# A change to a kernel

A Trainium2 kernel in raw Bass. Each change is traced through the code before it is run; then its result is given, and at the end why.

## The inputs

From the reference program:

~~~python
kernel_name = 'mk_flamingo_gated_d1_seqx_r8_e6acc1'
~~~

The reference program's inputs, by name, type and shape:

~~~text
x: float32 [16, 56, 128]
ctx_1024: float32 [16, 1500, 128]
mask_BxS2_bf1: bool [16, 1500]
g_xattn: float32 [1]
g_ffn: float32 [1]
L0_xattn_ln1_s: float32 [128]
L0_xattn_ln1_b: float32 [128]
L0_xattn_lnc_s: float32 [128]
L0_xattn_lnc_b: float32 [128]
L0_xattn_Wq: float32 [128, 1024]
L0_xattn_Wkv: float32 [128, 2048]
L0_xattn_null_kv: float32 [2, 64]
L0_xattn_Wo: float32 [1024, 128]
L0_xattn_lno_s: float32 [128]
L0_xattn_lno_b: float32 [128]
L0_ffn_wr: float32 [128, 8]
L0_ffn_br: float32 [8]
L0_ffn_w1: float32 [8, 128, 512]
L0_ffn_b1: float32 [8, 512]
L0_ffn_w2: float32 [8, 512, 128]
L0_ffn_b2: float32 [8, 128]
~~~

## The kernel

This version passes the check below. Parts that the changes do not touch are left out, as marked.

~~~python
import concourse.bass as bass
from concourse import mybir
from contextlib import ExitStack
def gated_cross_attention_moe_kernel(nc, x, ctx, mask, cols, rows, Wq, Wkv, Wo, wr, w1, b1, w2, b2,
                                     ident_f32, ident_f16, out):
    fp32, fp16 = mybir.dt.float32, mybir.dt.float16
    ALU = mybir.AluOpType
    ACT = mybir.ActivationFunctionType
    AX = mybir.AxisListType.X
    B, NQ, D = x.shape
    NKEY = ctx.shape[1]
    INNER = Wq.shape[1]
    H = 16
    DH = INNER // H
    NP = H // 2
    E, _, F = w1.shape
    FC = F // 128
    NC = 12
    CK = NKEY // NC
    R = H * NQ
    HR = R // 2
    RT = R // 128
    KB = NKEY // 3
    NMX = 3 * RT
    TT = 2 * NQ
    NT = B // 2
    NTOK = B * NQ
    GT = NT // 2
    NG = 2
    GTOK = GT * TT
    HC = NC // 2
    PB = 4
    ATT_SCALE = float(H) ** -0.5
    W_SCALE = 64.0
    SHIFT = 10 * 0.6931471805599453
    MASKED = 60000.0
    MASK_BIAS = 1.0e37
    TP = CK + 1
    ctx_v = ctx.rearrange("b (p c) d -> b p c d", c=NC)
    x_v = x.rearrange("(t u) n d -> (u n) t d", u=2)
    out_v = out.rearrange("(t u) n d -> (u n) t d", u=2)
    r_dram = nc.dram_tensor("r_scratch", (2, R), fp32, kind="Internal").ap()
    es = ExitStack()
    with es:
        def sb(name, shape, dt=fp32):
            return es.enter_context(nc.sbuf_tensor(name, shape, dt))
        def sem(name):
            return es.enter_context(nc.semaphore(name))
        raw = sb("raw", [CK, 2, NC, D])
        zf = sb("zf", [CK, NC, D])
        zh = sb("zh", [CK, 2, NC, D], fp16)
        zl = sb("zl", [CK, 2, NC, D], fp16)
        zTh = sb("zTh", [D, 2, NKEY], fp16)
        zTl = sb("zTl", [D, 2, NKEY], fp16)
        qh = sb("qh", [D, 2, R], fp16)
        ql = sb("ql", [D, 2, R], fp16)
        PP = sb("PP", [128, 2, PB, R], fp16)
        Ph, Pl = PP[0:CK, 0], PP[0:CK, 1]
        mask_s = sb("mask_s", [CK, B, NC], mybir.dt.uint8)
        maskf = sb("maskf", [CK, B, NC])
# ... lines 61 to 77 left out
        mhalf = sb("mhalf", [128, NC])
# ... lines 79 to 90 left out
        idh = sb("idh", [128, 128], fp16)
        T = sb("T", [D, D])
# ... lines 93 to 102 left out
        M = early[:, 0:H * D].rearrange("p (h d) -> p h d", d=D)
        Wq_s = early[:, 0:INNER]
        Wkv_s = early[:, INNER:3 * INNER]
        NH = 2 * FC * GTOK
# ... lines 107 to 138 left out
        wl = sb("wl", [128, E, 2, F], fp16)
        moe = sb("moe", [TT, NT, D])
        b2s = sb("b2s", [TT, GT, D])
        S = es.enter_context(nc.psum_tensor("S", [128, 4, 512], fp32))
        A = es.enter_context(nc.psum_tensor("A", [128, 2, 512], fp32))
        X = es.enter_context(nc.psum_tensor("X", [128, 2, 512], fp32))
        Xh = X[:, :, :].bitcast(fp16)
        XT = [Xh[:, i, 0:HC * TP].rearrange("p (c k) -> p c k", k=TP) for i in range(2)]
        ld_x = sem("ld_x")
        ld_wq = sem("ld_wq")
        ld_wk = sem("ld_wk")
        ld_wv = sem("ld_wv")
        ld_wo = sem("ld_wo")
        ld_cols = sem("ld_cols")
# ... lines 153 to 190 left out
        sim_done = sem("sim_done")
        hi_done = sem("hi_done")
        e_done = sem("e_done")
        lo_done = sem("lo_done")
        pv_done = sem("pv_done")
        a_copied = sem("a_copied")
        zt_ready = sem("zt_ready")
        zth_copied = sem("zth_copied")
        ztl_copied = sem("ztl_copied")
        q_ready = sem("q_ready")
        qhi_done = sem("qhi_done")
        qlo_done = sem("qlo_done")
        null_done = sem("null_done")
        mx_ready = sem("mx_ready")
        mx_red = sem("mx_red")
# ... lines 206 to 214 left out
        split1_done = sem("split1_done")
        split2h_done = sem("split2h_done")
        split2_done = sem("split2_done")
# ... lines 218 to 220 left out
        y_done = sem("y_done")
# ... lines 222 to 242 left out
            def __init__(self, s, wait_ge):
                self.sem, self.wait_ge, self.base, self.n = s, wait_ge, 0, 0
            def wait(self):
                self.wait_ge(self.sem, self.base + self.n)
            def link(self, ins):
                ins.then_inc(self.sem, 1)
                self.n += 1
                self.wait()
        def waiter(eng, gate):
            def wait_ge(s, value):
                eng.wait_ge(s, value)
                if not isinstance(value, int):
                    eng.sem_inc(gate, 1)
            return wait_ge
        def ahead(b, c):
            return (b, c + 2) if c + 2 < NC else (b + 1, c + 2 - NC)
        Y_PE, Y_DVE, X1_DVE, XT_PE, XT_ACT = 9, 13, 22, 24, 29
        EXPERTS_SPLIT = {0: (0, 1), 1: (2, 3), B - 2: (4, 5), B - 1: (6, 7)}
        EXPERTS_LOADED = {0: (2, 3), 1: (4, 5), B - 2: (6, 7)}
        def flags(b):
            return dict(main=b >= 0, prep=b + 1 < B, znext=b + 2 < B, load=b + 3 < B,
                        tail=b >= 1, b_ge2=b >= 2, y=b >= 2 and b % 2 == 0, t0y=b >= 3 and b % 2 == 1,
                        prev=b >= 0, wexp=EXPERTS_SPLIT.get(b, ()), wload=EXPERTS_LOADED.get(b, ()),
                        group=b == B - 1)
        STEADY = [flags(4), flags(5)]
        for f_ in STEADY:
            f_["load"] = True
        def iterate(eng, body, last):
            for b in (-1, 0, 1):
                body(b, b % 2, flags(b))
            with eng.Fori(2, last - 1, 2) as i:
                body(i, 0, STEADY[0])
                body(i + 1, 1, STEADY[1])
            for b in range(last, B):
                body(b, b % 2, flags(b))
        block = es.enter_context(nc.Block())
        @block.sync
        def _(sp):
# ... lines 281 to 290 left out
            for dst, src in ((wr_s[:, :], wr), (b1_s[:, :], b1.rearrange("e (f p) -> (e f) p", p=128)),
                             (b2_s[:, :], b2)):
                sp.dma_start(dst, src).then_inc(ld_f, 16)
            def load_expert(e):
                if e >= 2:
                    sp.wait_ge(wsplit, e - 1)
                sp.dma_start(wst[:, e % 2, 0, :], w1[e]).then_inc(ld_we[e % 2], 16)
                sp.dma_start(wst[:, e % 2, 1, :].rearrange("p (f d) -> p f d", d=D),
                             w2[e].rearrange("(f p) d -> p f d", p=128)).then_inc(ld_we[e % 2], 16)
            load_expert(0)
            load_expert(1)
            wait_ge = waiter(sp, sp_gate)
            def move_null(n):
                wait_ge(null_done, 2 * n + 2)
                sp.dma_start(null7[:, :], nullrow[0:1, :].rearrange("o (r t) -> o r t", t=RT)).then_inc(null_in, 16)
            def body(b, p, f):
                if f["load"]:
                    wait_ge(zc_done, b + 2)
                    wait_ge(stats_done, b + 2)
                    sp.dma_start(raw[:, 1 - p], ctx_v[b + 3]).then_inc(ld_ctx[1 - p], 16)
                if f["tail"]:
                    wait_ge(a_copied, b)
                    if f["b_ge2"]:
                        wait_ge(r_done, b - 1)
                    sp.dma_start(S7[:, :], Af[0:1, :].rearrange("o (r t) -> o r t", t=RT)).then_inc(s7_in, 16)
                if f["tail"]:
                    wait_ge(r_done, b)
                    sp.dma_start(r_dram[0, :].rearrange("(r t) -> r t", t=RT), R7[:, :]).then_inc(r_out, 16)
                    wait_ge(r_out, 16 * b)
                    if f["b_ge2"]:
                        wait_ge(an_done, b - 1)
                    sp.dma_start(Rb[:, :], r_dram[0:1, :].partition_broadcast(128)).then_inc(rb_in, 16)
                if f["znext"]:
                    wait_ge(t7_done, b + 2)
                    move_null(b + 2)
                for e in f["wload"]:
                    load_expert(e)
            move_null(0)
            iterate(sp, body, B - 4)
            b = B
            sp.wait_ge(a_copied, b)
            sp.wait_ge(r_done, b - 1)
            sp.dma_start(S7[:, :], Af[0:1, :].rearrange("o (r t) -> o r t", t=RT)).then_inc(s7_in, 16)
            sp.wait_ge(r_done, b)
            sp.dma_start(r_dram[0, :].rearrange("(r t) -> r t", t=RT), R7[:, :]).then_inc(r_out, 16)
            sp.wait_ge(r_out, 16 * b)
            sp.wait_ge(an_done, b - 1)
# ... lines 338 to 343 left out
        def _(pool):
            wait_ge = waiter(pool, pool_gate)
            ch = Chain(pool_step, wait_ge)
            def ln_small(s, m, r, t1, t2, eps, done=None, gain=1.0):
                n = m.shape[1]
                ch.link(pool.tensor_tensor(t1, s[:, :, 1], s[:, :, 4], ALU.add))
                ch.link(pool.tensor_scalar(m, t1, 0.5, 0.0, ALU.mult, ALU.add))
                ch.link(pool.tensor_tensor(t1, s[:, :, 1], s[:, :, 4], ALU.subtract))
                ch.link(pool.tensor_tensor(t2, t1, t1, ALU.mult))
                ch.link(pool.tensor_scalar(t1, t2, D / 4.0, float(D) * eps, ALU.mult, ALU.add))
                ch.link(pool.tensor_tensor(t2, s[:, :, 2], s[:, :, 5], ALU.add))
                ch.link(pool.tensor_tensor(t2, t1, t2, ALU.add))
                ch.link(pool.tensor_scalar(t1, t2, gain / D, 0.0, ALU.mult, ALU.add))
                ins = pool.tensor_tensor(r, t1, mhalf[0:m.shape[0], 0:n], ALU.pow)
                ins.then_inc(done, 1) if done else ch.link(ins)
            def wide(v):
                return v.unsqueeze(2).broadcast_to([CK, NC, D])
            def znorm():
                ln_small(st[:, :, :], mu[:, :], rs[:, :], tmp1[:, :], tmp2[:, :], 1e-6)
            def centre(p):
                ins = pool.tensor_tensor(zf[:, :, :], raw[:, p], wide(mu[:, :]), ALU.subtract)
                ins.then_inc(zc_done, 1)
                return ins
            def scale():
                ch.link(pool.tensor_tensor(zf[:, :, :], zf[:, :, :], wide(rs[:, :]), ALU.mult))
            def split(n, p, c0, done, hi_done=None):
                cols = mcol[:, n, c0:c0 + HC] if isinstance(n, int) else \
                    mcol[:, :, :].rearrange("p b c -> p (b c)")[:, bass.ds(n * NC + c0, HC)]
                ch.link(pool.tensor_copy(zh[:, p, c0:c0 + HC, 0], cols))
                hi, lo, z = zh[:, p, c0:c0 + HC, 1:D], zl[:, p, c0:c0 + HC, 1:D], zf[:, c0:c0 + HC, 1:D]
                ins = pool.tensor_scalar(hi, z, 1.0, 0.0, ALU.mult, ALU.add)
                if hi_done:
                    ins.then_inc(hi_done, 1)
                    wait_ge(hi_done, n + 1)
                else:
                    ch.link(ins)
                pool.tensor_tensor(lo, z, hi, ALU.subtract).then_inc(done, 1)
            def normalise(u):
                ch.link(pool.tensor_tensor(An[:, :, :], Af[:, :].rearrange("d (h n) -> d h n", n=NQ),
                                           Rb[:, :].rearrange("d (h n) -> d h n", n=NQ), ALU.mult))
                ch.link(pool.tensor_scalar(Anh[:, :, u, :], An[:, :, :], 1.0, 0.0, ALU.mult, ALU.add))
                pool.tensor_tensor(Anl[:, :, u, :], An[:, :, :], Anh[:, :, u, :], ALU.subtract).then_inc(an_done, 1)
            def split_expert(e):
                w = wst[:, e % 2]
                pool.wait_ge(ld_we[e % 2], 32 * (e // 2 + 1))
                ch.link(pool.tensor_scalar(w, w, W_SCALE, 0.0, ALU.mult, ALU.add))
                ch.link(pool.tensor_scalar(wh[:, e], w, 1.0, 0.0, ALU.mult, ALU.add))
                pool.tensor_tensor(wl[:, e], w, wh[:, e], ALU.subtract).then_inc(wsplit, 1)
            pool.memset(mhalf[:, :], -0.5)
            pool.memset(zl[:, :, :, 0:1], 0.0)
            for e in range(E):
                pool.memset(erow[:, e:e + 1], float(e - E))
            ch.link(pool.memset(rowmask[:, :], 1.0 / W_SCALE))
            ch.link(pool.memset(rowmask[0:1, :], 0.0))
            ch.link(pool.memset(rowbias[:, :], 0.0))
            ch.link(pool.memset(rowbias[0:1, :], -1.0))
            pool.memset(T[0:1, :], 0.0).then_inc(const_ready, 1)
            def ln_tiles(i, eps, n, gain=1.0):
                pool.wait_ge(x8_stats, i + 1)
                ln_small(st8[:, 0:n, :], mu8[:, 0:n], rs8[:, 0:n], t81[:, 0:n], t82[:, 0:n], eps, x8_small, gain)
            e1, e2 = 1e-5, 1e-6
            ln_tiles(0, e1 * e2 / (1 + e2), NT, 1 + e2)
            pool.wait_ge(c0_var, 1)
            pool.tensor_tensor(rs[:, :], tmp1[:, :], mhalf[0:CK, 0:NC], ALU.pow).then_inc(c0_rs, 1)
            def halves(i, cs):
                pool.wait_ge(xt_copied, i + 1)
                ch.link(pool.tensor_scalar(xTh[:, cs], xT[:, cs], 1.0, 0.0, ALU.mult, ALU.add))
                pool.tensor_tensor(xTl[:, cs], xT[:, cs], xTh[:, cs], ALU.subtract).then_inc(xhl_done, 1)
            halves(0, slice(0, GTOK))
            halves(1, slice(GTOK, NTOK))
# ... lines 414 to 417 left out
            def body(b, p, f):
                if f["prep"] and f["main"]:
                    if f["tail"]:
                        wait_ge(pv_done, NC * b)
                        wait_ge(e_done, NC * b)
                    split(b + 1, 1 - p, HC, split2_done, split2h_done)
                    rows = mbias[:, b + 1, :] if isinstance(b, int) else \
                        mbias[:, :, :].rearrange("p b c -> p (b c)")[:, bass.ds((b + 1) * NC, NC)]
                    pool.tensor_copy(mb[:, 1 - p, :], rows).then_inc(mb_done, 1)
                if f["znext"]:
                    wait_ge(stats_done, b + 3)
                    znorm()
                    wait_ge(split2_done, b + 2)
                    centre(p)
                    wait_ge(zc_done, b + 3)
                    scale()
                    if f["main"]:
                        wait_ge(pv_done, NC * b + HC)
                    split(b + 2, p, 0, split1_done)
                if f["group"]:
                    ln_tiles(1, 1e-6, GT)
                    ln_tiles(2, 1e-5, GT)
                if f["tail"]:
                    wait_ge(rb_in, 16 * b)
                    if f["b_ge2"] and p == 1:
                        wait_ge(y_ready, b - 1)
                    normalise(1 - p)
                for e in f["wexp"]:
                    split_expert(e)
            LN_STEPS = 9
            PER = 1 + LN_STEPS + 1 + 2 + 2
# ... lines 449 to 471 left out
            def tiles(v):
                return v.unsqueeze(2).broadcast_to([TT, GT, D])
            def features(v):
                return v.unsqueeze(1).broadcast_to([TT, GT, D])
# ... lines 476 to 488 left out
        def _(act):
            act.dma_start(cols_s[:, :], cols).then_inc(ld_cols, 16)
            act.dma_start(idf[:, :], ident_f32).then_inc(ld_idf, 16)
            act.dma_start(idh[:, :], ident_f16).then_inc(ld_idh, 16)
            for s in range(6):
                dst = (WqT, WkT, WvT)[s // 2]
                act.wait_ge(wt_ready, s + 1)
                act.activation(dst[:, 4 * (s % 2):4 * (s % 2) + 4, :].rearrange("p t d -> p (t d)"),
                               X[:, s % 2, :], ACT.Copy,
                               scale=ATT_SCALE * W_SCALE if s < 2 else 1.0).then_inc(wt_copied, 1)
            def xt_copy(i, scale, bias):
                act.wait_ge(xt_ready, i + 1)
                act.activation(xT[:, (i % 2) * GTOK:(i % 2 + 1) * GTOK], (A[:, i] if i < 2 else X[:, 1])[:, 0:GTOK],
                               ACT.Identity, scale=scale, bias=bias).then_inc(xt_copied, 1)
# ... lines 503 to 505 left out
            for s in range(4):
                h0 = 8 * (s // 2) + s % 2
                act.wait_ge(g_ready, s + 1)
                act.activation(Gh[:, h0:h0 + 7:2, :], S[:, s, :].rearrange("p (t d) -> p t d", d=D),
                               ACT.Copy).then_inc(ghi_done, 1)
            def scores_of(c):
                return S[0:CK, 2 * (c % 2):2 * (c % 2) + 2, 0:HR]
            def exps(b, c, p):
                s = scores_of(c)
                act.wait_ge(sim_done, NC * b + c + 1)
                if not (isinstance(b, int) and NC * b + c < PB):
                    act.wait_ge(pv_done, NC * b + c + 1 - PB)
                if c == 0:
                    act.wait_ge(mb_done, b + 1)
                act.activation(s, s, ACT.Exp, bias=mb[:, p, c:c + 1]).then_inc(e_done, 1)
            def exps_hi(b, c):
                act.wait_ge(e_done, NC * b + c + 1)
                act.activation(Ph[:, c % PB, :].rearrange("p (a r) -> p a r", a=2), scores_of(c),
                               ACT.Copy).then_inc(hi_done, 1)
            def value_copy(k):
                h0 = 8 * (k // 2) + k % 2
                act.wait_ge(m_ready, k + 1)
                act.activation(M[:, h0:h0 + 7:2, :], A[:, k % 2, :].rearrange("p (t d) -> p t d", d=D),
                               ACT.Copy, scale=W_SCALE).then_inc(m_copied, 1)
            def zt_copy(nb, p, j):
                dst, done = ((zTh, zth_copied), (zTl, ztl_copied))[j % 2]
                c0 = HC * CK * (j // 2)
                act.wait_ge(zt_ready, 4 * nb + j + 1)
                act.activation(dst[:, p, c0:c0 + HC * CK].rearrange("p (c k) -> p c k", k=CK),
                               XT[j % 2][:, :, 0:CK], ACT.Copy).then_inc(done, 1)
            def queries(n, p, j):
                query_hi(n, p, j, X[:, j, 0:HR])
                if j == 0:
                    act.wait_ge(null_in, 16 * n)
                null_scores(j, X[0:1, j, 0:HR])
            def query_hi(n, p, j, bank):
                act.wait_ge(q_ready, 2 * n + j + 1)
                act.activation(qh[:, p, j * HR:(j + 1) * HR], bank, ACT.Identity,
                               scale=rowmask[:, 0:1], bias=rowbias[:, 0:1]).then_inc(qhi_done, 1)
            def null_scores(j, row):
                act.activation(nullrow[0:1, j * HR:(j + 1) * HR], row, ACT.Copy,
                               scale=-1.0 / W_SCALE).then_inc(null_done, 1)
            def body(b, p, f):
                nb, np_ = b + 1, 1 - p
                for c in range(NC):
                    exp_slot = (f["main"] and c + 2 < NC) or (f["prep"] and c + 2 >= NC)
                    shifts_early = c == 9 and f["prep"] and f["main"]
                    queries_early = c >= 10 and f["znext"] and f["main"] and (f["y"] or c == 11)
                    if c == 11 and not f["main"]:
                        queries(b + 2, p, 1)
                    if exp_slot:
                        exps(*ahead(b, c), p if c + 2 < NC else np_)
                    if shifts_early:
                        shifts(nb, np_)
                    if queries_early:
                        queries(b + 2, p, c - 10)
                    if exp_slot:
                        exps_hi(*ahead(b, c))
                    if c == 9 and not f["main"]:
                        shifts(nb, np_)
                    if c == 10 and not f["main"]:
                        act.wait_ge(nv_ready, 1)
                        act.activation(NVb[:, :], A[0:TT, 0, 0:D], ACT.Copy).then_inc(m_copied, 1)
                        act.wait_ge(b1_ready, 1)
                        act.activation(b1T[:, :], A[:, 1, 0:E * FC], ACT.Copy).then_inc(b1_copied, 1)
                    if c == 10 and f["znext"] and not queries_early:
                        queries(b + 2, p, 0)
                    if f["group"] and c == 9:
                        xt_copy(2, 1.0, 0.0)
            def shifts(nb, np_):
                act.wait_ge(mt_ready, nb + 1)
                act.activation(qh[0:1, np_, :].rearrange("o (r t) -> o r t", t=RT),
                               X[0:1, :, :].rearrange("o a r -> o (a r)")[:, 0:R]
                               .rearrange("o (t r) -> o r t", t=RT), ACT.Copy).then_inc(slot_done, 1)
                act.wait_ge(t7_done, nb + 1)
                act.activation(P07[:, np_, :], t7[:, :], ACT.Exp).then_inc(p0_done, 1)
            value_copy(0)
            for j in range(4):
                zt_copy(0, 0, j)
            for j in range(2):
                query_hi(0, 0, j, S[:, 2 + j, 0:HR])
            for j in range(2):
                null_scores(j, S[0:1, 2 + j, 0:HR])
            for k in range(1, 4):
                value_copy(k)
# ... lines 591 to 600 left out
            def hidden(g):
                n, f = divmod(g, FC)
                s = S[:, g % 4, 0:GTOK]
                act.wait_ge(h_ready, g + 1)
                act.activation(s, s, ACT.Gelu, scale=1.0 / W_SCALE,
                               bias=b1T[:, FC * (n % E) + f:FC * (n % E) + f + 1]).then_inc(gf_done, 1)
                act.wait_ge(gf_done, g + 1)
                if n >= 2:
                    act.wait_ge(ye_ready, GT * (n - 1))
                act.activation(gh[:, n % 2, f, :], s, ACT.Copy).then_inc(gh_done, 1)
            def one_hot_copy(g):
                act.wait_ge(ohT_ready, g + 1)
                act.activation(onehT[:, g * GT:(g + 1) * GT, :].rearrange("e t n -> e (t n)"), X[0:E, 1, 0:GTOK],
                               ACT.Copy).then_inc(ohT_copied, 1)
            def bias2_copy(g):
                act.wait_ge(b2_ready, g + 1)
                if g:
                    act.wait_ge(moe_fin, g)
                act.activation(b2s[:, :, :].rearrange("p t d -> p (t d)"), X[0:TT, 1, :],
                               ACT.Copy).then_inc(b2_copied, 1)
            for g in range(NG * E * FC):
                if g == 5:
# ... lines 623 to 633 left out
        def _(dve):
            ch = Chain(dve_step, dve.wait_ge)
            def stats(dst, src, n, done):
                for c in range(n):
                    ins = dve.bn_stats(dst[:, c, :], src[:, c, :])
                ins.then_inc(done, 1)
            def wide8(v, n=NT):
                return v.unsqueeze(2).broadcast_to([TT, n, D])
            def wide12(v):
                return v.unsqueeze(2).broadcast_to([CK, NC, D])
            def apply_norm(i, dst, src, n, done):
                dve.wait_ge(x8_small, i + 1)
                ch.link(dve.tensor_tensor(dst, src, wide8(mu8[:, 0:n], n), ALU.subtract))
                ins = dve.tensor_tensor(dst, dst, wide8(rs8[:, 0:n], n), ALU.mult)
                ch.link(ins) if done is None else ins.then_inc(done, 1)
            def build_t():
                dve.wait_ge(const_ready, 1)
                dve.wait_ge(ld_cols, 16)
                dve.wait_ge(ld_idf, 16)
                ch.link(dve.tensor_scalar(T[:, :], idf[:, :], lnc_s, None, ALU.mult))
                ch.link(dve.tensor_scalar(T[0:1, :], T[0:1, :], 0.0, lnc_s[0:1, :], ALU.mult, ALU.subtract))
                ch.link(dve.tensor_copy(T[:, 0:1], lnc_b))
                dve.tensor_copy(nvrep[:, :], nv_c.broadcast_to([128, TT])).then_inc(t_ready, 1)
            def mask_columns():
                dve.wait_ge(ld_m, 16)
                ch.link(dve.tensor_copy(maskf[:, :, :], mask_s[:, :, :]))
                ch.link(dve.tensor_scalar(mbias[:, :, :], maskf[:, :, :], 1.0, MASK_BIAS, ALU.subtract, ALU.mult))
                dve.tensor_scalar(mcol[:, :, :], maskf[:, :, :], 1.0 - MASKED, MASKED, ALU.mult,
                                  ALU.add).then_inc(mask_ready, 1)
            def g_low(s):
                h0 = 8 * (s // 2) + s % 2
                dve.wait_ge(ghi_done, s + 1)
                dve.tensor_tensor(Gl[:, h0:h0 + 7:2, :], S[:, s, :].rearrange("p (t d) -> p t d", d=D),
                                  Gh[:, h0:h0 + 7:2, :], ALU.subtract).then_inc(glo_done, 1)
            def halves():
                dve.wait_ge(xt_copied, 3)
                ch.link(dve.tensor_copy(xTh[:, 0:GTOK], xT[:, 0:GTOK]))
                dve.tensor_tensor(xTl[:, 0:GTOK], xT[:, 0:GTOK], xTh[:, 0:GTOK], ALU.subtract).then_inc(xhl_done, 1)
# ... lines 672 to 724 left out
            def tokens():
                ts = slice(0, GT)
                dve.wait_ge(x8_small, 3)
                ch.link(dve.tensor_tensor(xn[:, ts, :], x_s[:, ts, :], wide8(mu8[:, 0:GT], GT), ALU.subtract))
                dve.tensor_tensor(xn[:, ts, :], xn[:, ts, :], wide8(rs8[:, 0:GT], GT), ALU.mult).then_inc(xt_in, 1)
# ... lines 730 to 743 left out
            def sub(b, c):
                k = c % PB
                dve.wait_ge(hi_done, NC * b + c + 1)
                dve.tensor_tensor(Pl[:, k, :].rearrange("p (a r) -> p a r", a=2),
                                  S[0:CK, 2 * (c % 2):2 * (c % 2) + 2, 0:HR],
                                  Ph[:, k, :].rearrange("p (a r) -> p a r", a=2), ALU.subtract).then_inc(lo_done, 1)
            def reciprocals(b, p):
                dve.wait_ge(s7_in, 16 * (b + 1))
                dve.wait_ge(p0_done, b + 1)
                ch.link(dve.tensor_tensor(tot7[:, :], S7[:, :], P07[:, p, :], ALU.add))
                dve.reciprocal(R7[:, :], tot7[:, :]).then_inc(r_done, 1)
            def take_y(b, bank):
                dve.wait_ge(y_ready, b)
                dst = y_s[:, :, :].rearrange("p t d -> p (t d)")
                lo_ = (b - 2) * (D // 2)
                v = dst[:, lo_:lo_ + D] if isinstance(b, int) else dst[:, bass.ds(lo_, D)]
                dve.scalar_tensor_tensor(v, X[0:TT, bank, 0:D], 1.0 / W_SCALE, NVb[:, :], ALU.mult,
                                         ALU.add).then_inc(y_done, 2)
            def queries(n, p, j, banks=X):
                dve.wait_ge(null_done, 2 * n + j + 1)
                dve.scalar_tensor_tensor(ql[:, p, j * HR:(j + 1) * HR], banks[:, j, 0:HR], rowmask[:, 0:1],
                                         qh[:, p, j * HR:(j + 1) * HR], ALU.mult,
                                         ALU.subtract).then_inc(qlo_done, 1)
            def zt_copy(nb, p, j):
                dst, done = ((zTh, zth_copied), (zTl, ztl_copied))[j % 2]
                c0 = HC * CK * (j // 2)
                dve.wait_ge(zt_ready, 4 * nb + j + 1)
                dve.tensor_copy(dst[:, p, c0:c0 + HC * CK].rearrange("p (c k) -> p c k", k=CK),
                                XT[j % 2][:, :, 0:CK]).then_inc(done, 1)
            def a_copy(b, b_ge1):
                dve.wait_ge(pv_done, NC * b + NC)
                if b_ge1:
                    dve.wait_ge(an_done, b)
                dve.tensor_copy(Af[:, :].rearrange("d (a r) -> d a r", a=2), A[:, :, 0:HR]).then_inc(a_copied, 1)
            def context_stats(n, p, ks, ld_value):
                if ks[0] == 0:
                    dve.wait_ge(zc_done, n)
                    dve.wait_ge(ld_ctx[p], ld_value)
                for k in ks:
                    ins = dve.bn_stats(st[:, k, :], raw[:, p, k, :])
                if ks[-1] == NC - 1:
                    ins.then_inc(stats_done, 1)
            def reduce(nb, j):
                blk, t = divmod(j, RT)
                dve.wait_ge(mx_ready, NMX * nb + j + 1)
                dve.reduce_max(mx3[:, t, blk:blk + 1], X[:, j % 2, 0:KB], AX).then_inc(mx_red, 1)
            def body(b, p, f):
                nb, np_ = b + 1, 1 - p
                for c in range(NC):
# ... lines 793 to 815 left out
                    late = c == 10 and not f["y"]
                    if c >= 10 and f["znext"] and not late:
                        queries(b + 2, p, c - 10)
                    if c == 9 and f["load"]:
                        context_stats(b + 3, 1 - p, range(HC), 16 * ((b - p) // 2 + 2 + p) if isinstance(b, int)
                                      else (b - p) * 8 + 32 + 16 * p)
                    zts = f["main"] and f["prep"]
                    if c < 2 and zts:
                        zt_copy(nb, np_, 2 * c)
                        zt_copy(nb, np_, 2 * c + 1)
                    if (f["main"] and c + 2 < NC) or (f["prep"] and c + 2 >= NC):
                        sub(*ahead(b, c))
                    if f["znext"] and late:
                        queries(b + 2, p, c - 10)
                    if maxima and c < 8:
                        reduce(nb, j0 + 2)
                    if c < 2 and zts:
                        if f["znext"]:
                            context_stats(b + 2, p, range(HC + 3 * c, HC + 3 * c + 3), None)
                    if f["group"]:
                        if c == 0:
                            dve.wait_ge(y_done, NT)
                            stats(st8, y_s[:, 0:GT, :], GT, x8_stats)
                        if 2 <= c <= 4:
# ... lines 840 to 865 left out
            YB = [A[0:TT, 0, 0:D], A[0:TT, 1, 0:D], X[0:TT, 0, 0:D]]
            def gather(n, t):
                k, e = GT * n + t, n % E
                tile = (n // E) * GT + t
                dve.wait_ge(ye_ready, k + 1)
                if e == 0:
                    dve.tensor_scalar(moe[:, tile, :], YB[k % 3], onehs[:, tile, e:e + 1], None,
                                      ALU.mult).then_inc(ye_done, 1)
                else:
                    dve.wait_ge(ye_done, k - GT + 1)
                    dve.scalar_tensor_tensor(moe[:, tile, :], YB[k % 3], onehs[:, tile, e:e + 1], moe[:, tile, :],
                                             ALU.mult, ALU.add).then_inc(ye_done, 1)
            def low(g):
                n, f = divmod(g, FC)
                dve.wait_ge(gh_done, g + 1)
                dve.tensor_tensor(gl[n % 2][:, f, :], S[:, g % 4, 0:GTOK], gh[:, n % 2, f, :],
                                  ALU.subtract).then_inc(gl_done, 1)
            def finish(g):
                ts = slice(g * GT, (g + 1) * GT)
                dve.wait_ge(ye_done, GT * E * (g + 1))
                dve.wait_ge(b2_copied, g + 1)
                dve.tensor_tensor(moe[:, ts, :], moe[:, ts, :], b2s[:, :, :], ALU.add).then_inc(moe_fin, 1)
                dve.wait_ge(moe_fin, g + 1)
                dve.scalar_tensor_tensor(xn[:, ts, :], moe[:, ts, :], gates[:, 1:2], x_s[:, ts, :], ALU.mult,
                                         ALU.add).then_inc(fin_done, 1)
# ... lines 891 to 913 left out
        def _(pe):
# ... lines 915 to 934 left out
            def head_product(s, i, lhs, rhs, bank):
                h = 8 * (s // 2) + s % 2 + 2 * i
                r0 = DH * (h % 2)
                return mm(bank[:, i * D:(i + 1) * D], lhs[r0:r0 + DH, h // 2, :], rhs[r0:r0 + DH, h // 2, :],
                          start=True, stop=True)
            def transpose_tokens(i, t0, bank):
                pe.wait_ge(xt_in, i + 1)
                for t in range(GT):
                    ins = pe.transpose(bank[:, t * TT:(t + 1) * TT], xn[:, t0 + t, :], idf[0:TT, 0:TT])
                ins.then_inc(xt_ready, 1)
# ... lines 945 to 952 left out
            def value_step(k):
                if k < 16:
                    s, i = divmod(k, 4)
                    if i == 0:
                        pe.wait_ge(*((xt_copied, s + 1) if s < 2 else (m_copied, s - 1)))
                    ins = head_product(s, i, WvT, Wo_s, A[:, s % 2, :])
                    if i == 3:
                        ins.then_inc(m_ready, 1)
                elif k < 16 + NP:
                    t = k - 16
                    if t == 0:
                        pe.wait_ge(m_copied, 3)
                    ins = mm(A[0:TT, 0, 0:D], nvrep[:, :], Wo_s[:, t, :], start=(t == 0), stop=(t == NP - 1))
                    if t == NP - 1:
                        ins.then_inc(nv_ready, 1)
                else:
                    pe.wait_ge(ld_f, 16 * 4)
                    pe.wait_ge(m_copied, 4)
                    pe.transpose(A[:, 1, 0:E * FC], b1_s[:, :], idf[0:E * FC, 0:E * FC]).then_inc(b1_ready, 1)
            def sim(b, c, p):
                if c == 0:
                    pe.wait_ge(slot_done, b + 1)
                    pe.wait_ge(qlo_done, 2 * b + 2)
                    pe.wait_ge(zth_copied, 2 * b + 2)
                    pe.wait_ge(ztl_copied, 2 * b + 2)
                if not (isinstance(b, int) and NC * b + c < 2):
                    pe.wait_ge(lo_done, NC * b + c - 1)
                ks = slice(c * CK, (c + 1) * CK)
                for n, (z, q) in enumerate(((zTh, qh), (zTh, ql), (zTl, qh))):
                    for a in range(2):
                        ins = mm(S[0:CK, 2 * (c % 2) + a, 0:HR], z[:, p, ks], q[:, p, a * HR:(a + 1) * HR],
                                 start=(n == 0), stop=(n == 2))
                ins.then_inc(sim_done, 1)
            def pv(b, c, p, b_ge1, half):
                if c == 0 and half == 0:
                    if b_ge1:
                        pe.wait_ge(a_copied, b)
                    else:
                        pe.wait_ge(m_copied, 5)
                        pe.wait_ge(m_split, 1)
                        pe.wait_ge(b1_copied, 1)
                k, n = c % PB, 0
                if half == 0:
                    pe.wait_ge(hi_done, NC * b + c + 1)
                for z, q, a in ((zh, Ph, 0), (zh, Ph, 1), (zl, Ph, 0), (zl, Ph, 1), (zh, Pl, 0), (zh, Pl, 1)):
                    if n // 3 == half:
                        if n == 4:
                            pe.wait_ge(lo_done, NC * b + c + 1)
                        ins = mm(A[:, a, 0:HR], z[:, p, c, :], q[:, k, a * HR:(a + 1) * HR],
                                 start=(c == 0 and n < 2), stop=(c == NC - 1 and n >= 4))
                    n += 1
                if half == 1:
                    ins.then_inc(pv_done, 1)
            def zt(nb, p, j):
                z = (zh, zl)[j % 2]
                for i in range(HC):
                    ins = pe.transpose(XT[j % 2][:, i, 0:CK], z[:, p, HC * (j // 2) + i, :], idh[0:CK, 0:CK])
                ins.then_inc(zt_ready, 1)
            def queries(n, p, j, n_ge1, banks=X):
                if n_ge1 and j == 0:
                    pe.wait_ge(slot_done, n)
                xh, xl = (v[:, n * NQ:(n + 1) * NQ] if isinstance(n, int) else v[:, bass.ds(n * NQ, NQ)]
                          for v in (xTh, xTl))
                for i in range(H // 2):
                    h = j * (H // 2) + i
                    o = banks[:, j, i * NQ:(i + 1) * NQ]
                    mm(o, Gh[:, h, :], xh, start=True, stop=False)
                    mm(o, Gh[:, h, :], xl, start=False, stop=False)
                    ins = mm(o, Gl[:, h, :], xh, start=False, stop=True)
                ins.then_inc(q_ready, 1)
            def aux(b, p, c, part, f):
                nb, np_ = b + 1, 1 - p
                if c == 0 and part < 2 and f["main"]:
                    pe.wait_ge(qlo_done, 2 * nb + 1 + part)
                    if part == 0:
                        if f["t0y"]:
                            pe.wait_ge(y_done, b - 1)
                        pe.wait_ge(split1_done, nb + 1)
                    zt(nb, np_, part)
                if c == 1 and part < 2 and f["main"]:
                    pe.wait_ge((split2h_done, split2_done)[part], nb + 1)
                    pe.wait_ge((zth_copied, ztl_copied)[part], 2 * nb + 1)
                    zt(nb, np_, 2 + part)
                if 2 <= c <= 8:
                    j = 3 * (c - 2) + part
                    blk, t = divmod(j, RT)
                    if j < 2:
                        pe.wait_ge((zth_copied, ztl_copied)[j], 2 * nb + 2)
                        if not f["main"]:
                            pe.wait_ge(qhi_done, 2)
                    else:
                        pe.wait_ge(mx_red, NMX * nb + j - 1)
                    mm(X[:, j % 2, 0:KB], qh[:, np_, t:R:RT], zTh[:, np_, blk * KB:(blk + 1) * KB],
                       start=True, stop=True).then_inc(mx_ready, 1)
                    if not f["main"] and j % 2:
                        value_step(4 + j // 2)
                if c == 9 and not f["main"] and part == 1:
                    value_step(14)
                    value_step(15)
                if c == 9 and part == 2:
                    pe.wait_ge(mneg_done, nb + 1)
                    for t in range(RT):
                        ins = mm(X[0:1, t // 4, (t % 4) * 128:(t % 4 + 1) * 128], mneg[:, t:t + 1], idh[:, :],
                                 start=True, stop=True)
                    ins.then_inc(mt_ready, 1)
                    if not f["main"]:
                        for k in range(16, 17 + NP):
                            value_step(k)
                if c == 10 and part >= 1 and f["znext"]:
                    queries(b + 2, p, part - 1, True)
            def project(b, bank):
                pe.wait_ge(an_done, b)
                for h in range(H):
                    ah, al = (v[:, h, :, :].rearrange("d u n -> d (u n)") for v in (Anh, Anl))
                    y = X[0:TT, bank, 0:D]
                    mm(y, ah, Mh[:, h, :], start=(h == 0), stop=False)
                    mm(y, ah, Ml[:, h, :], start=False, stop=False)
                    ins = mm(y, al, Mh[:, h, :], start=False, stop=(h == H - 1))
                ins.then_inc(y_ready, 2)
            def body(b, p, f):
                for c in range(NC):
                    scores = f["main"] if c + 2 < NC else f["prep"]
                    if c == 10 and f["main"]:
                        pv(b, c, p, f["tail"], 0)
                        pv(b, c, p, f["tail"], 1)
                    experts = f["group"] and c == NC - 1
                    if experts:
                        route(0)
                        pv(b, c, p, f["tail"], 0)
                        up(0)
                        up(1)
                        pv(b, c, p, f["tail"], 1)
                    if scores:
                        sim(*ahead(b, c), p if c + 2 < NC else 1 - p)
                    for part in range(3):
                        if f["prep"]:
                            aux(b, p, c, part, f)
                        if f["main"] and c != 10 and not experts and part < 2:
                            pv(b, c, p, f["tail"], part)
                    if f["group"] and c == 9:
                        transpose_tokens(1, 0, X[:, 1])
                    if experts:
                        up(2)
                        up(3)
                    if c == NC - 1 and f["y"]:
                        if f["znext"]:
                            pe.wait_ge(qlo_done, 2 * b + 5)
                        else:
                            pe.wait_ge(slot_done, b + 2)
                        project(b, 0)
            def route(g):
                pe.wait_ge(xt_copied, g + 3)
                for t in range(GT):
                    tile = g * GT + t
                    ins = mm(X[0:TT, 1, t * E:(t + 1) * E], xT[:, tile * TT:(tile + 1) * TT], wr_s[:, :],
                             start=True, stop=True)
                ins.then_inc(sc_ready, 1)
            def one_hot(g):
                pe.wait_ge(oneh_done, g + 1)
                for t in range(GT):
                    ins = pe.transpose(X[0:E, 1, t * TT:(t + 1) * TT], oneh[:, g * GT + t, :], idf[0:TT, 0:TT])
                ins.then_inc(ohT_ready, 1)
            def bias2(g):
                pe.wait_ge(ohT_copied, g + 1)
                for t in range(GT):
                    ins = mm(X[0:TT, 1, t * D:(t + 1) * D], onehT[:, g * GT + t, :], b2_s[:, :],
                             start=True, stop=True)
                ins.then_inc(b2_ready, 1)
# ... lines 1121 to 1135 left out
            YB = [A[0:TT, 0, 0:D], A[0:TT, 1, 0:D], X[0:TT, 0, 0:D]]
# ... lines 1137 to 1152 left out
            pe.wait_ge(ld_wo, 16)
            for k in range(4):
                value_step(k)
            pe.wait_ge(ld_idh, 16)
            pe.wait_ge(split1_done, 1)
            pe.wait_ge(wt_copied, 6)
            zt(0, 0, 0)
            zt(0, 0, 1)
            pe.wait_ge(split2_done, 1)
            pe.wait_ge(zth_copied, 1)
            zt(0, 0, 2)
            pe.wait_ge(ztl_copied, 1)
            zt(0, 0, 3)
            pe.wait_ge(xhl_done, 2)
            pe.wait_ge(glo_done, 4)
            queries(0, 0, 0, False, S[:, 2:4, :])
            queries(0, 0, 1, False, S[:, 2:4, :])
            iterate(pe, body, B - 2)
            LEAD = FC + 1
# ... lines 1172 to 1174 left out
            for k in range(NG * E * GT):
# ... lines 1176 to 1183 left out
                if k == XT_PE:
                    pe.wait_ge(y_done, B)
                    transpose_tokens(2, GT, X[:, 1])
                if k == 28:
# ... lines 1188 to 1192 left out
_INS = ['Wq', 'Wkv', 'Wo', 'wr', 'w1', 'b1', 'w2', 'b2']
def kernel(**inputs):
# ... lines 1195 to 1200 left out
    def give(name, a):
        arrays[name] = a
        args.append(nc.dram_tensor(name, a.shape, _mybir.dt.from_np(a.dtype), kind="ExternalInput").ap())
# ... lines 1204 to 1207 left out
    give("cols_dram", _np.stack([inputs["L0_xattn_lnc_s"], inputs["L0_xattn_lnc_b"], inputs["L0_xattn_ln1_s"],
                                 inputs["L0_xattn_ln1_b"], _np.tile(nk, 2), _np.tile(nv, 2)], axis=1))
# ... lines 1210 to 1216 left out
    args.append(nc.dram_tensor("out_dram", (16, 56, 128), _mybir.dt.float32, kind="ExternalOutput").ap())
# ... lines 1218 to 1221 left out
~~~

## The check

Each version is built for the chip and then run in the instruction-level simulator with its race detector on. The run must end, and the outputs must be finite and agree with the reference within bounds. A version can fail by a data race, a semaphore race, a deadlock, NaN or inf, wrong values, a read of memory that it has not written, or a refusal by the build. The simulator fills memory that was never written with NaN and refuses most reads of bytes that still belong to an earlier tile.

## Change 1, to the kernel above

~~~diff
--- before.py
+++ after.py
@@ -20,7 +20,8 @@
     R = H * NQ
     HR = R // 2
     RT = R // 128
-    KB = NKEY // 3
+    KC = NC // 3
+    KB = KC * CK
     NMX = 3 * RT
     TT = 2 * NQ
     NT = B // 2
@@ -35,7 +36,6 @@
     SHIFT = 10 * 0.6931471805599453
     MASKED = 60000.0
     MASK_BIAS = 1.0e37
-    TP = CK + 1
     ctx_v = ctx.rearrange("b (p c) d -> b p c d", c=NC)
     x_v = x.rearrange("(t u) n d -> (u n) t d", u=2)
     out_v = out.rearrange("(t u) n d -> (u n) t d", u=2)
@@ -48,10 +48,11 @@
             return es.enter_context(nc.semaphore(name))
         raw = sb("raw", [CK, 2, NC, D])
         zf = sb("zf", [CK, NC, D])
-        zh = sb("zh", [CK, 2, NC, D], fp16)
-        zl = sb("zl", [CK, 2, NC, D], fp16)
-        zTh = sb("zTh", [D, 2, NKEY], fp16)
-        zTl = sb("zTl", [D, 2, NKEY], fp16)
+        z_hi = sb("z_hi", [128, 2, NC, D], fp16)
+        z_lo = sb("z_lo", [128, 2, NC, D], fp16)
+        zh, zl = z_hi[0:CK], z_lo[0:CK]
+        zTh = sb("zTh", [D, 2, NC, 128], fp16)
+        zTl = sb("zTl", [D, 2, NC, 128], fp16)
         qh = sb("qh", [D, 2, R], fp16)
         ql = sb("ql", [D, 2, R], fp16)
         PP = sb("PP", [128, 2, PB, R], fp16)
@@ -142,8 +143,6 @@
         S = es.enter_context(nc.psum_tensor("S", [128, 4, 512], fp32))
         A = es.enter_context(nc.psum_tensor("A", [128, 2, 512], fp32))
         X = es.enter_context(nc.psum_tensor("X", [128, 2, 512], fp32))
-        Xh = X[:, :, :].bitcast(fp16)
-        XT = [Xh[:, i, 0:HC * TP].rearrange("p (c k) -> p c k", k=TP) for i in range(2)]
         ld_x = sem("ld_x")
         ld_wq = sem("ld_wq")
         ld_wk = sem("ld_wk")
@@ -194,9 +193,8 @@
         lo_done = sem("lo_done")
         pv_done = sem("pv_done")
         a_copied = sem("a_copied")
-        zt_ready = sem("zt_ready")
-        zth_copied = sem("zth_copied")
-        ztl_copied = sem("ztl_copied")
+        zth_in = sem("zth_in")
+        ztl_in = sem("ztl_in")
         q_ready = sem("q_ready")
         qhi_done = sem("qhi_done")
         qlo_done = sem("qlo_done")
@@ -303,7 +301,18 @@
             def move_null(n):
                 wait_ge(null_done, 2 * n + 2)
                 sp.dma_start(null7[:, :], nullrow[0:1, :].rearrange("o (r t) -> o r t", t=RT)).then_inc(null_in, 16)
+            def turn(p, half):
+                cs = slice(half * HC, (half + 1) * HC)
+                for z, zT, landed in ((z_hi, zTh, zth_in), (z_lo, zTl, ztl_in)):
+                    sp.dma_start_transpose(zT[:, p, cs, :],
+                                           z[:, p, cs, :].rearrange("p c d -> p (c d)")).then_inc(landed, 16)
             def body(b, p, f):
+                if f["prep"] and f["main"]:
+                    wait_ge(sim_done, NC * b)
+                    wait_ge(split1_done, b + 2)
+                    turn(1 - p, 0)
+                    wait_ge(split2_done, b + 2)
+                    turn(1 - p, 1)
                 if f["load"]:
                     wait_ge(zc_done, b + 2)
                     wait_ge(stats_done, b + 2)
@@ -325,6 +334,10 @@
                     move_null(b + 2)
                 for e in f["wload"]:
                     load_expert(e)
+            sp.wait_ge(split1_done, 1)
+            turn(0, 0)
+            sp.wait_ge(split2_done, 1)
+            turn(0, 1)
             move_null(0)
             iterate(sp, body, B - 4)
             b = B
@@ -389,7 +402,9 @@
                 ch.link(pool.tensor_scalar(w, w, W_SCALE, 0.0, ALU.mult, ALU.add))
                 ch.link(pool.tensor_scalar(wh[:, e], w, 1.0, 0.0, ALU.mult, ALU.add))
                 pool.tensor_tensor(wl[:, e], w, wh[:, e], ALU.subtract).then_inc(wsplit, 1)
-            pool.memset(mhalf[:, :], -0.5)
+            ch.link(pool.memset(mhalf[:, :], -0.5))
+            ch.link(pool.memset(z_hi[96:128], 0.0))
+            ch.link(pool.memset(z_lo[96:128], 0.0))
             pool.memset(zl[:, :, :, 0:1], 0.0)
             for e in range(E):
                 pool.memset(erow[:, e:e + 1], float(e - E))
@@ -527,12 +542,6 @@
                 act.wait_ge(m_ready, k + 1)
                 act.activation(M[:, h0:h0 + 7:2, :], A[:, k % 2, :].rearrange("p (t d) -> p t d", d=D),
                                ACT.Copy, scale=W_SCALE).then_inc(m_copied, 1)
-            def zt_copy(nb, p, j):
-                dst, done = ((zTh, zth_copied), (zTl, ztl_copied))[j % 2]
-                c0 = HC * CK * (j // 2)
-                act.wait_ge(zt_ready, 4 * nb + j + 1)
-                act.activation(dst[:, p, c0:c0 + HC * CK].rearrange("p (c k) -> p c k", k=CK),
-                               XT[j % 2][:, :, 0:CK], ACT.Copy).then_inc(done, 1)
             def queries(n, p, j):
                 query_hi(n, p, j, X[:, j, 0:HR])
                 if j == 0:
@@ -580,8 +589,6 @@
                 act.wait_ge(t7_done, nb + 1)
                 act.activation(P07[:, np_, :], t7[:, :], ACT.Exp).then_inc(p0_done, 1)
             value_copy(0)
-            for j in range(4):
-                zt_copy(0, 0, j)
             for j in range(2):
                 query_hi(0, 0, j, S[:, 2 + j, 0:HR])
             for j in range(2):
@@ -764,12 +771,6 @@
                 dve.scalar_tensor_tensor(ql[:, p, j * HR:(j + 1) * HR], banks[:, j, 0:HR], rowmask[:, 0:1],
                                          qh[:, p, j * HR:(j + 1) * HR], ALU.mult,
                                          ALU.subtract).then_inc(qlo_done, 1)
-            def zt_copy(nb, p, j):
-                dst, done = ((zTh, zth_copied), (zTl, ztl_copied))[j % 2]
-                c0 = HC * CK * (j // 2)
-                dve.wait_ge(zt_ready, 4 * nb + j + 1)
-                dve.tensor_copy(dst[:, p, c0:c0 + HC * CK].rearrange("p (c k) -> p c k", k=CK),
-                                XT[j % 2][:, :, 0:CK]).then_inc(done, 1)
             def a_copy(b, b_ge1):
                 dve.wait_ge(pv_done, NC * b + NC)
                 if b_ge1:
@@ -819,17 +820,13 @@
                     if c == 9 and f["load"]:
                         context_stats(b + 3, 1 - p, range(HC), 16 * ((b - p) // 2 + 2 + p) if isinstance(b, int)
                                       else (b - p) * 8 + 32 + 16 * p)
-                    zts = f["main"] and f["prep"]
-                    if c < 2 and zts:
-                        zt_copy(nb, np_, 2 * c)
-                        zt_copy(nb, np_, 2 * c + 1)
                     if (f["main"] and c + 2 < NC) or (f["prep"] and c + 2 >= NC):
                         sub(*ahead(b, c))
                     if f["znext"] and late:
                         queries(b + 2, p, c - 10)
                     if maxima and c < 8:
                         reduce(nb, j0 + 2)
-                    if c < 2 and zts:
+                    if c < 2 and f["main"]:
                         if f["znext"]:
                             context_stats(b + 2, p, range(HC + 3 * c, HC + 3 * c + 3), None)
                     if f["group"]:
@@ -973,14 +970,13 @@
                 if c == 0:
                     pe.wait_ge(slot_done, b + 1)
                     pe.wait_ge(qlo_done, 2 * b + 2)
-                    pe.wait_ge(zth_copied, 2 * b + 2)
-                    pe.wait_ge(ztl_copied, 2 * b + 2)
+                    pe.wait_ge(zth_in, 16 * (2 * b + 2))
+                    pe.wait_ge(ztl_in, 16 * (2 * b + 2))
                 if not (isinstance(b, int) and NC * b + c < 2):
                     pe.wait_ge(lo_done, NC * b + c - 1)
-                ks = slice(c * CK, (c + 1) * CK)
                 for n, (z, q) in enumerate(((zTh, qh), (zTh, ql), (zTl, qh))):
                     for a in range(2):
-                        ins = mm(S[0:CK, 2 * (c % 2) + a, 0:HR], z[:, p, ks], q[:, p, a * HR:(a + 1) * HR],
+                        ins = mm(S[:, 2 * (c % 2) + a, 0:HR], z[:, p, c, :], q[:, p, a * HR:(a + 1) * HR],
                                  start=(n == 0), stop=(n == 2))
                 ins.then_inc(sim_done, 1)
             def pv(b, c, p, b_ge1, half):
@@ -1003,11 +999,6 @@
                     n += 1
                 if half == 1:
                     ins.then_inc(pv_done, 1)
-            def zt(nb, p, j):
-                z = (zh, zl)[j % 2]
-                for i in range(HC):
-                    ins = pe.transpose(XT[j % 2][:, i, 0:CK], z[:, p, HC * (j // 2) + i, :], idh[0:CK, 0:CK])
-                ins.then_inc(zt_ready, 1)
             def queries(n, p, j, n_ge1, banks=X):
                 if n_ge1 and j == 0:
                     pe.wait_ge(slot_done, n)
@@ -1022,28 +1013,24 @@
                 ins.then_inc(q_ready, 1)
             def aux(b, p, c, part, f):
                 nb, np_ = b + 1, 1 - p
-                if c == 0 and part < 2 and f["main"]:
-                    pe.wait_ge(qlo_done, 2 * nb + 1 + part)
-                    if part == 0:
-                        if f["t0y"]:
-                            pe.wait_ge(y_done, b - 1)
-                        pe.wait_ge(split1_done, nb + 1)
-                    zt(nb, np_, part)
-                if c == 1 and part < 2 and f["main"]:
-                    pe.wait_ge((split2h_done, split2_done)[part], nb + 1)
-                    pe.wait_ge((zth_copied, ztl_copied)[part], 2 * nb + 1)
-                    zt(nb, np_, 2 + part)
                 if 2 <= c <= 8:
                     j = 3 * (c - 2) + part
                     blk, t = divmod(j, RT)
                     if j < 2:
-                        pe.wait_ge((zth_copied, ztl_copied)[j], 2 * nb + 2)
-                        if not f["main"]:
+                        if j == 0:
+                            pe.wait_ge(zth_in, 16 * (2 * nb + 1))
+                            if f["t0y"]:
+                                pe.wait_ge(y_done, b - 1)
+                        if f["main"]:
+                            pe.wait_ge(qlo_done, 2 * nb + 1 + j)
+                        else:
                             pe.wait_ge(qhi_done, 2)
                     else:
                         pe.wait_ge(mx_red, NMX * nb + j - 1)
-                    mm(X[:, j % 2, 0:KB], qh[:, np_, t:R:RT], zTh[:, np_, blk * KB:(blk + 1) * KB],
-                       start=True, stop=True).then_inc(mx_ready, 1)
+                    if j == RT:
+                        pe.wait_ge(zth_in, 16 * (2 * nb + 2))
+                    mm(X[:, j % 2, 0:KB].rearrange("p (c k) -> p c k", k=CK), qh[:, np_, t:R:RT],
+                       zTh[:, np_, blk * KC:(blk + 1) * KC, 0:CK], start=True, stop=True).then_inc(mx_ready, 1)
                     if not f["main"] and j % 2:
                         value_step(4 + j // 2)
                 if c == 9 and not f["main"] and part == 1:
@@ -1156,13 +1143,6 @@
             pe.wait_ge(ld_idh, 16)
             pe.wait_ge(split1_done, 1)
             pe.wait_ge(wt_copied, 6)
-            zt(0, 0, 0)
-            zt(0, 0, 1)
-            pe.wait_ge(split2_done, 1)
-            pe.wait_ge(zth_copied, 1)
-            zt(0, 0, 2)
-            pe.wait_ge(ztl_copied, 1)
-            zt(0, 0, 3)
             pe.wait_ge(xhl_done, 2)
             pe.wait_ge(glo_done, 4)
             queries(0, 0, 0, False, S[:, 2:4, :])
~~~

### Trace

1. The hunks in order:
- `KB = KC * CK` with `KC = NC // 3` = 4; `TP`, `Xh` and `XT` go.
- `z_hi`/`z_lo` get 128 partitions, with `zh, zl` views on 0:CK. `zTh`/`zTl` become [D, 2, 12, 128].
- `zt_ready`, `zth_copied` and `ztl_copied` give way to `zth_in` and `ztl_in`.
- SP gains `turn`, called twice per batch in the body and twice in the prologue.
- Pool gains memsets of partitions 96:128, linked.
- ACT and DVE lose `zt_copy`; the DVE stats guard becomes `f["main"]`.
- PE `sim` waits on the new semaphores and writes all 128 rows of S. `zt` goes, and `aux` moves its waits to j = 0, 1 and RT.
- The PE prologue loses its transposes.

2. Sizes. The output (16, 56, 128) gives B=16, NQ=56, R=896, HR=448, RT=7, NMX=21. KB = 4*CK equals the old NKEY/3, at most 512 fp32 columns, one bank. `zTh` grows by (128-CK)*48 bytes per partition, likewise `zTl`. The full SBUF total cannot be formed from the printed lines, and the growth is small.

3. Are the padding rows written before the transposing DMA reads them? `z_hi[96:128]` and `z_lo[96:128]` are set to 0.0, each through `ch.link`, before any `split`. Rows 0:CK of columns 1:D come from `split`, column 0 of zh from its `tensor_copy`, and column 0 of zl from the memset that follows the linked one; for batch 0, VectorE writes chunks 0-5 of zh and of zl's columns 1:D instead. The pad memset can overlap rows 96..CK-1, but the link completes it first. SP waits on `split1_done`/`split2_done`, incremented later on Pool, except the first `split1_done`, which VectorE raises behind a wait on Pool's later `c0_rs`. So the source is written, provided CK is at least 96, which the chosen start implies.

4. Legality of the transpose. The source is [128, 768] fp16, the destination [128, 6, 128] in SBUF, issued from SP. The Trainium skill's DMA page asks for HWDGE, 2-byte data, an SBUF destination, a partition count that is a multiple of 16 and 32-byte alignment. All hold: the half offset is 6*128*2 = 1536 bytes. The same page warns against two transposing streams; all transposes here are on SP, so there is one stream.

5. Layout. Chunk c of zT holds feature d against key row p. `sim` takes `z[:, p, c, :]`, 128 columns, into S[0:128], and `exps` reads only 0:CK. The maxima take `blk * KC:(blk + 1) * KC, 0:CK`: blk 0 covers chunks 0-3, blk 1 covers 4-7, blk 2 covers 8-11. Half 0 is chunks 0-5, so j = 0..6 need half 0 alone, j = 7..13 need both and j = 14 onward need half 1. The wait at `j == RT` matches that split.

6. Does the j = 0 product read `qh` too early? It reads columns `t:R:RT`, across both halves, yet waits only for `qlo_done` 2nb+1. Formerly 2nb+2 was also waited at c = 0. In body b at c = 2, `sim(b, 4)` precedes `aux` and waits `lo_done` NC*b+3, from `sub(b, 2)`. DVE reaches that sub only after `queries(b+1, p, 1)`, which waited `null_done` 2n+2, which ACT raises after `query_hi` for half 1. The ordering stays, because VectorE and ScalarE queues are strict FIFO per the skill.

7. Does `turn` overwrite a live zT or deadlock? In body b the target is buffer 1-p, last used by batch b-1. `wait_ge(sim_done, NC * b)` covers all its sims, and its maxima came before those sims through `slot_done`. For b=0 the value is 0 and buffer 1 is unused. `split1_done` 2 is raised by Pool in body -1. `split2_done` b+2 comes from the head of Pool's body b, which needs `pv_done` NC*b and `e_done` NC*b, work of batch b-1 and no later SP step. No cycle appears among the printed lines. Some Pool and DVE body lines are left out.

8. Does Pool overwrite z while a DMA reads it? `split(b+2, p, 0)` waits `pv_done` NC*b+HC. Those pv steps follow `sim(b, 0)`, which waits both semaphores at 16*(2b+2). The full count covers both halves of batch b only if nothing else has added to it, which leads to the next step.

9. Which increments can meet each wait? In the prologue SP does:
`sp.wait_ge(split1_done, 1)`, `turn(0, 0)`, `sp.wait_ge(split2_done, 1)`, `turn(0, 1)`.
Each `turn` issues one DMA with `.then_inc(zth_in, 16)` and one with `.then_inc(ztl_in, 16)`. PE in body -1, c = 2, j = 0 does `pe.wait_ge(zth_in, 16 * (2 * nb + 1))` with nb=0, that is 16. It means to know that half 0 has landed.

10. Can half 1 be in flight then? Between the two turns SP waits only `split2_done`, raised by Pool's subtraction for chunks 6-11. Nothing in Pool's split waits on `zth_in`, and SP never waits on it. So both DMAs on `zth_in` may run together. Value 16 can be made of increments from half 0, half 1 or a mixture. The skill's DMA page says completion is not FIFO per issuing engine, and that two in-flight DMAs sharing a semaphore let an intermediate wait pass before the earlier one has landed. One queue therefore supplies no closing order.

11. Middle trip, b=4, nb=5: PE waits 16*11 = 176. Half 0 of batch 5 should bring 160 to 176, half 1 176 to 192. SP waits only `split2_done` 6 between them, so the same ambiguity recurs. Last prep trip, b=14: the wait is 16*31 = 496, with half 1 again unordered. The waits at 16*(2nb+2) for both halves of one batch are totals within that batch.

12. Contrast inside the kernel: `ld_we` waits at 32 for its pair together, `ld_ctx` has one semaphore per buffer, and `r_out` is waited before the next use. The new wait at the odd multiple of 16 is the partial count on a semaphore with two live DMAs. Its stale-read consequence would be zTh chunks 0-3 read before landing, a data race with the same root.

13. Weighing. Layout, padding, bank reuse and `qh` ordering close. The fault is the partial wait on `zth_in`, first reached at body -1, j = 0. A detector that follows increments should report that the wait can be met by either half's DMA, a semaphore race. A build objection to the transpose operands remains a smaller possibility, and a pass would require DMAs on one queue to be taken as completing in order.

Verdict before the run: it fails with a semaphore race (chance of passing: 23 in 100).

### Result

The version failed with a semaphore race.

~~~text
SemaphoreRace: PE (I-3412) waits for semaphore $152 zth_in >= 16, which can be met by SP (I-69) (incremented it to 16) and also by SP (I-72) (incremented it to 32): on hardware the wait may pass after either.
~~~

## Trying a fix

Steps 9 and 10 found this. PE (I-3412) is the j = 0 wait for 16 on zth_in; SP (I-69) is half 0's transpose and SP (I-72) half 1's. Each half needs its own hi semaphore. ztl_in is waited only for both halves, so it stays shared.

~~~diff
--- before.py
+++ after.py
@@ -195,4 +195,5 @@
         a_copied = sem("a_copied")
         zth_in = sem("zth_in")
+        zth2_in = sem("zth2_in")
         ztl_in = sem("ztl_in")
         q_ready = sem("q_ready")
@@ -304,5 +305,5 @@
             def turn(p, half):
                 cs = slice(half * HC, (half + 1) * HC)
-                for z, zT, landed in ((z_hi, zTh, zth_in), (z_lo, zTl, ztl_in)):
+                for z, zT, landed in ((z_hi, zTh, (zth_in, zth2_in)[half]), (z_lo, zTl, ztl_in)):
                     sp.dma_start_transpose(zT[:, p, cs, :],
                                            z[:, p, cs, :].rearrange("p c d -> p (c d)")).then_inc(landed, 16)
@@ -971,5 +972,6 @@
                     pe.wait_ge(slot_done, b + 1)
                     pe.wait_ge(qlo_done, 2 * b + 2)
-                    pe.wait_ge(zth_in, 16 * (2 * b + 2))
+                    pe.wait_ge(zth_in, 16 * (b + 1))
+                    pe.wait_ge(zth2_in, 16 * (b + 1))
                     pe.wait_ge(ztl_in, 16 * (2 * b + 2))
                 if not (isinstance(b, int) and NC * b + c < 2):
@@ -1019,5 +1021,5 @@
                     if j < 2:
                         if j == 0:
-                            pe.wait_ge(zth_in, 16 * (2 * nb + 1))
+                            pe.wait_ge(zth_in, 16 * (nb + 1))
                             if f["t0y"]:
                                 pe.wait_ge(y_done, b - 1)
@@ -1029,5 +1031,5 @@
                         pe.wait_ge(mx_red, NMX * nb + j - 1)
                     if j == RT:
-                        pe.wait_ge(zth_in, 16 * (2 * nb + 2))
+                        pe.wait_ge(zth2_in, 16 * (nb + 1))
                     mm(X[:, j % 2, 0:KB].rearrange("p (c k) -> p c k", k=CK), qh[:, np_, t:R:RT],
                        zTh[:, np_, blk * KC:(blk + 1) * KC, 0:CK], start=True, stop=True).then_inc(mx_ready, 1)
~~~

Each hi semaphore gains 16 per batch. The next batch's turns follow move_null, whose null_done wait follows PE's query products, issued after sim(b, 0) and its waits; that orders ztl_in as well. The semaphore total returns to that of the passing kernel. The remaining risk is a second fault hidden by the first, in padding rows, PSUM reuse or left-out lines; none is visible, so passing is likely. Chance of passing: 80 in 100.

The patched version passed the check.

The run confirms that separate hi semaphores remove the report and that no further fault shows in the simulator; the patched version was not run on a chip. The patch cures the fault: a count of `16 * (nb + 1)` on `zth_in` now comes from first halves. It gives up nothing of the change. A wait in SP on `zth_in` between the two `turn` calls would also serve, but would give up their overlap.

## Why change 1 failed

The rule comes from the message and from the Trainium skill's DMA page: completion is not FIFO per issuing engine, and two in-flight DMAs that share a semaphore can fill each other's count. Before the change, `zth_copied` was incremented within each batch by copies of one engine (ScalarE for batch 0, VectorE for the later ones), each waiting on `zt_ready`, and PE waited for the first copy before it issued `zt` for the second half. By the skill's rule a chip could be harmed: PE could read chunks of `zTh` before they land (not run).

The trace in hindsight. The verdict before the run was right. Steps 9 and 10 decided it, and step 11 recounts correctly: 176 for nb = 5 and 496 for nb = 15.

Step 2 left the space total unformed, and step 4 argued that the transposes are legal; the failing version was built and ran to this wait, which settles both for the check. Step 7 rested partly on left-out Pool and DVE lines; the patched version keeps its SP waits and passed, so its doubt about a deadlock is settled for the simulator. Step 3's condition, CK at least 96, was inferred from the memset start.

To carry over. When a DMA replaces copies and is split into halves, check each wait for part of the total: if both halves increment one semaphore and nothing waits for the first before the second is issued, that count does not show which half landed.
